# Selective scan, causal attention and top-2 gated experts over four images

A Trainium2 kernel in raw Bass, and a series of changes to it. Each change is traced through the code, then its result is given.

Each of the five engine programs runs a loop over NB = 4 images: group normalisation of u, a four-direction selective scan into acc, a layer norm with Gelu and residual into x1, causal attention, then four gated experts. The sync engine loads u, the group blocks gm_w (a view of xd), the attention weights and the expert weights, which pass through a ring of 3 slots. Many buffers are shared between phases: work holds da, dbu and h and later the attention operands, while t1, t2 and t3 serve softplus, layer norm and softmax. Every hand-over is a semaphore whose count only rises, with thresholds mostly built from the loop indices; the vector engine seeds scan_done, acc_done and pair_used so that the first passes find their slots free. The vector engine also waits on its own semaphores in many places where one of its instructions depends on an earlier one.

## The inputs

The reference program's inputs, by name, type and shape:

~~~text
x: float32 [4, 384, 32, 32]
L0_conv_x_proj_weight: float32 [4, 44, 384]
L0_conv_dt_projs_weight: float32 [4, 384, 12]
L0_conv_dt_projs_bias: float32 [4, 384]
L0_conv_A_logs: float32 [1536, 16]
L0_conv_Ds: float32 [1536]
L0_conv_ln_weight: float32 [384]
L0_conv_ln_bias: float32 [384]
L1_attn_Wq: float32 [384, 384]
L1_attn_Wk: float32 [384, 384]
L1_attn_Wv: float32 [384, 384]
L1_ffn_gate_w: float32 [384, 4]
L1_ffn_gate_b: float32 [4]
L1_ffn_w1: float32 [4, 384, 1536]
L1_ffn_b1: float32 [4, 1536]
L1_ffn_w2: float32 [4, 1536, 384]
L1_ffn_b2: float32 [4, 384]
~~~

## The kernel

This version passes the check below.

~~~python
from contextlib import ExitStack
import concourse.bass as bass
from concourse import mybir
F32 = mybir.dt.float32
BF16 = mybir.dt.bfloat16
ALU = mybir.AluOpType
ACT = mybir.ActivationFunctionType
AX = mybir.AxisListType
P = 128
NB, C, HH, WW = 4, 384, 32, 32
L = HH * WW
CT = C // P
HALF = 512
NH = L // HALF
K, N, R = 4, 16, 12
BC = 2 * N
TT = L // P
NE, HID = 4, 4 * C
PAIRS = HID // (2 * P)
GROUP = C // 32
EPS = 1e-5
MASKED = -1e30
RING = 3
SCALE = float(C) ** -0.5
DTB, ALOG, DSK, LNW, LNB, CHAN = 0, K, K + K * N, 2 * K + K * N, 2 * K + K * N + 1, 2 * K + K * N + 2
def build(nc, x, xpw, dtw, chan, wqkv, gate_w, gate_b, b1, b2, wpk, gmat, lower, out):
    with ExitStack() as ctx:
        def sb(name, shape, dt=F32):
            return ctx.enter_context(nc.sbuf_tensor(name, shape, dt))
        def sem(name):
            return ctx.enter_context(nc.semaphore(name))
        u = sb("u", [P, CT, L])
        dt = sb("dt", [P, 2, CT, L])
        dtu = sb("dtu", [P, CT, L])
        bcs = sb("bcs", [P, 2, L], BF16)
        xd = sb("xd", [P, L])
        t1 = sb("t1", [P, L])
        t2 = sb("t2", [P, L])
        t3 = sb("t3", [P, L])
        work = sb("work", [P, 3, CT, L])
        cbc = sb("cbc", [P, L])
        acc = sb("acc", [P, CT, L])
        x1 = sb("x1", [P, CT, L])
        xln = sb("xln", [P, CT, L])
        ring = sb("ring", [P, RING, CT * 2 * P + 2 * C])
        hid = sb("hid", [P, 2, 2, HALF])
        ytmp = sb("ytmp", [P, CT, HALF])
        gbc = sb("gbc", [P, HALF])
        small = sb("small", [P, L + C + NE * P + P])
        gt = small[0:NE, 0:L]
        b2_sb = small[0:NE, L:L + C]
        sel4 = small[0:NE, L + C:L + C + NE * P].rearrange("p (e n) -> p e n", e=NE)
        selc = small[0:NE, L + C + NE * P:]
        dtw_sb = small[3 * BC:3 * BC + R, 0:K * C].rearrange("p (k c) -> p k c", k=K)
        ident = sb("ident", [P, P])
        tri = sb("tri", [P, P])
        mean_w = sb("mean_w", [P, P])
        sel = sb("sel", [P, BC, P], BF16)
        xpw_sb = sb("xpw_sb", [P, CT, K, 3 * BC + R])
        ch = sb("ch", [P, CT, CHAN])
        nega = sb("nega", [P, CT, K * N])
        dsum = sb("dsum", [P, CT])
        b1_sb = sb("b1_sb", [P, NE * 2 * PAIRS])
        gw_sb = sb("gw_sb", [P, CT, NE])
        gb_sb = sb("gb_sb", [P, NE])
        low_sb = sb("low_sb", [P, NE, NE])
        bn = sb("bn", [P, CT, NH, 6])
        mv = sb("mv", [P, CT, 2])
        gmean = sb("gmean", [P, CT])
        gvar = sb("gvar", [P, CT])
        grstd = sb("grstd", [P, CT])
        rmax = sb("rmax", [P, 2])
        nbias = sb("nbias", [P, 2])
        rsum = sb("rsum", [P, 2])
        rinv = sb("rinv", [P, 2])
        gs = sb("gs", [P, TT, NE])
        gp = sb("gp", [P, TT, NE])
        gr = sb("gr", [P, TT])
        gi = sb("gi", [P, TT])
        cgt = sb("cgt", [P, TT, NE, NE])
        ceq = sb("ceq", [P, TT, NE, NE])
        rank = sb("rank", [P, TT, NE])
        eps_c = sb("eps_c", [P, 1])
        one_c = sb("one_c", [P, 1])
        ps = ctx.enter_context(nc.psum_tensor("ps", [P, 8 * HALF], F32))
        def banks(a, n=1):
            return ps[:, a * HALF:(a + n) * HALF]
        PB, PM, PH, PY = 0, 2, 3, 5
        BLOCKS = [(j, o) for j in range(CT) for o in range(CT) if abs(j - o) <= 1]
        gm_w = xd[:, 0:len(BLOCKS) * P].rearrange("p (g n) -> p g n", n=P)
        da, dbu, h = (work[:, i] for i in range(3))
        qt, kt = work[:, 0], work[:, 1]
        vv = work[:, 2].rearrange("p t l -> p (t l)").rearrange("p (s c) -> p s c", c=C)
        prob = [t1, t2]
        pt = t3
        wq_sb = ring[:].rearrange("p r n -> p (r n)")[:, 0:CT * 3 * C].rearrange("p (t m n) -> p t m n", t=CT, m=3)
        c_load = sem("const_loaded")
        b1_full = sem("first_biases_loaded")
        c_mem = sem("const_zeroed")
        c_pool = sem("const_built")
        c_exp = sem("const_exp")
        c_dve = sem("const_scaled")
        x_full = sem("x_loaded")
        xres_full = sem("residual_loaded")
        gn_step = sem("gn_step")
        gm_full = sem("group_blocks_loaded")
        gn_psum = sem("gn_psum")
        gn_ln = sem("gn_log")
        gn_rstd = sem("gn_rstd")
        u_ready = sem("u_normed")
        acc_init = sem("acc_started")
        misc_full = sem("misc_full")
        misc_free = sem("misc_free")
        split_step = sem("split_step")
        sp_exp = sem("softplus_exp")
        sp_ln = sem("softplus_log")
        sp_corr = sem("softplus_corrected")
        sp_one = sem("softplus_rounded")
        dt_step = sem("dt_step")
        b_full = sem("b_row_full")
        dbu_done = sem("dbu_done")
        da_done = sem("da_done")
        scan_done = sem("scan_done")
        hc_done = sem("hc_done")
        acc_done = sem("acc_done")
        ln_mean = sem("ln_mean")
        ln_cent = sem("ln_centred")
        ln_sq = sem("ln_squared")
        ln_var = sem("ln_var")
        ln_log = sem("ln_log")
        ln_rstd = sem("ln_rstd")
        ln_out = sem("ln_out")
        ssm_act = sem("ssm_activated")
        x1_ssm = sem("x1_from_scan")
        wq_full = sem("wqkv_loaded")
        qkv_full = sem("qkv_full")
        qkv_v = sem("qkv_copied_vector")
        qkv_s = sem("qkv_copied_scalar")
        s_full = sem("scores_full")
        sm_step = sem("softmax_step")
        p_exp = sem("probs_exp")
        p_norm = sem("probs_normed")
        pt_full = sem("probs_turned")
        pt_copy = sem("probs_copied")
        o_full = sem("attn_out_full")
        x1_attn = sem("x1_from_attention")
        g_full = sem("gate_scores_full")
        g_step = sem("gate_step")
        g_exp = sem("gate_exp")
        g_norm = sem("gate_normed")
        g_turn = sem("gate_turned")
        g_copy = sem("gate_copied")
        b2_full = sem("b2_full")
        b2_add = sem("b2_added")
        w_full = [sem(f"weights_loaded_{i}") for i in range(RING)]
        pair_used = sem("pair_used")
        l1_full = sem("hidden_full")
        gelu_done = sem("gelu_done")
        sel_copy = sem("expert_row_selected")
        gbc_full = sem("gate_row_full")
        gbc_copy = sem("gate_row_copied")
        y_read = sem("expert_out_read")
        x1_ffn = sem("x1_from_experts")
        out_done = sem("out_stored")
        CONST_LOADS = 7
        GN_STEPS, SPLIT_STEPS, GATE_STEPS = 13, 6, 14
        MISC_K = NH + CT * NH + 2 * N
        QKV = 2 * CT * NH + TT
        block = ctx.enter_context(nc.Block())
        def rev(ap, k):
            return ap[:, ::-1] if k >= 2 else ap
        def by_rows(ap, k):
            return ap.rearrange("p (w h) -> p h w", w=WW) if k % 2 else ap.rearrange("p (h w) -> p h w", w=WW)
        def rows(ap):
            return ap.rearrange("p (h w) -> p h w", w=WW)
        @block.sync
        def _(sp):
            for dst, src in (
                (xpw_sb[:], xpw.rearrange("(t p) k m -> p t k m", p=P)),
                (dtw_sb, dtw),
                (ch[:], chan.rearrange("(t p) m -> p t m", p=P)),
                (b2_sb, b2),
                (gw_sb[:], gate_w.rearrange("(t p) m -> p t m", p=P)),
                (gb_sb[:], gate_b), (low_sb[:], lower),
            ):
                sp.dma_start(dst, src).then_inc(c_load, 16)
            sp.dma_start(b1_sb[:], b1).then_inc(b1_full, 16)
            sp.dma_start(gm_w, gmat.rearrange("g p n -> p g n")).then_inc(gm_full, 16)
            with sp.Fori(0, NB) as b:
                sp.wait_ge(x1_ssm, b * CT)
                sp.dma_start(u[:], x[bass.ds(b, 1)].rearrange("b (t p) l -> p (b t) l", p=P)).then_inc(x_full, 16)
                sp.wait_ge(dt_step, b * (9 * K) + 9 * K)
                sp.dma_start(u[:], x[bass.ds(b, 1)].rearrange("b (t p) l -> p (b t) l", p=P)).then_inc(xres_full, 16)
                sp.wait_ge(pair_used, b * (NE * NH * PAIRS) + RING)
                sp.dma_start(wq_sb, wqkv.rearrange("(t p) m n -> p t m n", p=P)).then_inc(wq_full, 16)
                sp.wait_ge(qkv_full, b * QKV + QKV)
                sp.dma_start(gm_w, gmat.rearrange("g p n -> p g n")).then_inc(gm_full, 16)
                with sp.Fori(0, NE) as e:
                    for chunk in range(NH):
                        for p in range(PAIRS):
                            sp.wait_ge(pair_used, (b * NE + e) * (NH * PAIRS) + (chunk * PAIRS + p + 1))
                            sp.dma_start(ring[:, p % RING, :],
                                         wpk[bass.ds(e * PAIRS + p, 1)].rearrange("g p n -> p (g n)")
                                         ).then_inc(w_full[p % RING], 16)
                sp.wait_ge(x1_ffn, b * (NE * NH) + NE * NH)
                sp.dma_start(out[bass.ds(b, 1)].rearrange("b (t p) l -> p (b t) l", p=P), x1[:]).then_inc(out_done, 16)
            sp.wait_ge(out_done, 16 * NB)
            sp.wait_ge(gm_full, 16 * (NB + 1))
        @block.gpsimd
        def _(pool):
            for t, value in ((ident[:], 0.0), (tri[:], 0.0), (sel[:], 0.0), (sel4, 0.0), (mean_w[:], 1.0 / C),
                             (eps_c[:], EPS), (one_c[:], 1.0)):
                pool.memset(t, value).then_inc(c_mem, 1)
            pool.wait_ge(c_mem, 7)
            pool.affine_select(out=ident[:], in_=ident[:], compare_op=ALU.not_equal, fill=1.0, base=0,
                               pattern=[[-1, P]], channel_multiplier=1).then_inc(c_pool, 1)
            pool.affine_select(out=tri[:], in_=tri[:], compare_op=ALU.is_ge, fill=MASKED, base=0,
                               pattern=[[-1, P]], channel_multiplier=1).then_inc(c_pool, 1)
            pool.affine_select(out=sel4, in_=sel4, compare_op=ALU.not_equal, fill=1.0, base=0,
                               pattern=[[-1, NE], [0, P]], channel_multiplier=1).then_inc(c_pool, 1)
            for part in range(3):
                pool.affine_select(out=sel[:], in_=sel[:], compare_op=ALU.not_equal, fill=1.0, base=-BC * part,
                                   pattern=[[-1, BC], [0, P]], channel_multiplier=1).then_inc(c_pool, 1)
                pool.wait_ge(c_pool, 4 + part)
            with pool.Fori(0, NB) as b:
                for k in range(K):
                    kk = b * K + k
                    for j in range(CT):
                        d = dt[:, k % 2, j, :]
                        pool.wait_ge(sp_ln, kk * CT + (j + 1))
                        pool.wait_ge(sp_corr, kk * CT + (j + 1))
                        pool.tensor_tensor(t2[:], t2[:], t3[:], ALU.add).then_inc(dt_step, 1)
                        pool.wait_ge(dt_step, kk * 9 + (3 * j + 1))
                        pool.tensor_tensor(d, d, t2[:], ALU.add).then_inc(dt_step, 1)
                        pool.wait_ge(dt_step, kk * 9 + (3 * j + 2))
                        pool.tensor_tensor(dtu[:, j, :], d, u[:, j, :], ALU.mult).then_inc(dt_step, 1)
                    with pool.Fori(0, N) as n:
                        g = kk * N + n
                        for j in range(CT):
                            if j == 0:
                                pool.wait_ge(misc_free, kk * MISC_K + n * 2 + (NH + CT * NH + 2))
                            pool.wait_ge(scan_done, g * CT + (CT + j + 1))
                            pool.tensor_tensor(h[:, j, :], h[:, j, :], cbc[:], ALU.mult).then_inc(hc_done, 1)
        @block.scalar
        def _(act):
            act.wait_ge(c_load, 16 * CONST_LOADS)
            act.wait_ge(b1_full, 16)
            act.wait_ge(c_mem, 7)
            act.activation(nega[:], ch[:, :, ALOG:ALOG + K * N], ACT.Exp).then_inc(c_exp, 1)
            def norm(c, src):
                for j in range(CT):
                    act.wait_ge(ln_cent, c * CT + (j + 1))
                    act.activation(dbu[:, j, :], src[:, j, :], ACT.Square).then_inc(ln_sq, 1)
                act.wait_ge(ln_var, c + 1)
                act.activation(t1[:], banks(PH, 2), ACT.Ln, bias=eps_c[:, 0:1]).then_inc(ln_log, 1)
                act.wait_ge(ln_log, c + 1)
                act.activation(t1[:], t1[:], ACT.Exp, scale=-0.5).then_inc(ln_rstd, 1)
            with act.Fori(0, NB) as b:
                act.wait_ge(gn_psum, b * 2 + 2)
                act.activation(gvar[:], banks(PB)[:, CT:2 * CT], ACT.Ln, bias=eps_c[:, 0:1]).then_inc(gn_ln, 1)
                act.wait_ge(gn_ln, b + 1)
                act.activation(grstd[:], gvar[:], ACT.Exp, scale=-0.5).then_inc(gn_rstd, 1)
                for k in range(K):
                    kk = b * K + k
                    m = kk * MISC_K
                    for s in range(NH):
                        if s == 0:
                            act.wait_ge(split_step, kk * SPLIT_STEPS)
                        act.wait_ge(misc_full, m + (s + 1))
                        act.activation(xd[0:3 * BC + R, s * HALF:(s + 1) * HALF], banks(PM)[0:3 * BC + R, :],
                                       ACT.Copy).then_inc(misc_free, 1)
                    for j in range(CT):
                        act.wait_ge(dt_step, kk * 9 + 3 * j)
                        bias = ch[:, j, DTB + k:DTB + k + 1]
                        for s in range(NH):
                            act.wait_ge(misc_full, m + (NH + j * NH + s + 1))
                            act.activation(t1[:, s * HALF:(s + 1) * HALF], banks(PM), ACT.Abs, bias=bias)
                            act.activation(dt[:, k % 2, j, s * HALF:(s + 1) * HALF], banks(PM), ACT.Relu,
                                           bias=bias).then_inc(misc_free, 1)
                        act.wait_ge(misc_free, m + (NH + j * NH + 2))
                        act.activation(t1[:], t1[:], ACT.Exp, scale=-1.0).then_inc(sp_exp, 1)
                        act.wait_ge(sp_exp, kk * CT + (j + 1))
                        act.activation(t2[:], t1[:], ACT.Ln, bias=one_c[:, 0:1]).then_inc(sp_ln, 1)
                    act.wait_ge(dt_step, kk * 9 + 9)
                    with act.Fori(0, N) as n:
                        g = kk * N + n
                        for j in range(CT):
                            act.wait_ge(scan_done, g * CT + (j + 1))
                            act.wait_ge(c_dve, 2)
                            act.activation(by_rows(da[:, j, :], k), rows(dt[:, k % 2, j, :]), ACT.Exp,
                                           scale=nega[:, j, bass.ds(n + k * N, 1)]).then_inc(da_done, 1)
                            if j == 0:
                                for s in range(NH):
                                    if s == 0:
                                        act.wait_ge(hc_done, g * CT)
                                    act.wait_ge(misc_full, m + n * 2 + (NH + CT * NH + s + 1))
                                    act.activation(by_rows(cbc[:], k)[:, s * (HH // NH):(s + 1) * (HH // NH), :],
                                                   rows(banks(PM)), ACT.Copy).then_inc(misc_free, 1)
                norm(b * 3, acc)
                for j in range(CT):
                    act.wait_ge(ln_out, b * (3 * CT) + (j + 1))
                    act.activation(dbu[:, j, :], acc[:, j, :], ACT.Gelu, scale=ch[:, j, LNW:LNW + 1],
                                   bias=ch[:, j, LNB:LNB + 1]).then_inc(ssm_act, 1)
                norm(b * 3 + 1, xln)
                for i in range(1, QKV, 2):
                    act.wait_ge(qkv_full, b * QKV + (i + 1))
                    if i < 2 * CT * NH:
                        dst = (qt, kt)[i // (CT * NH)][:, i // NH % CT, (i % NH) * HALF:(i % NH + 1) * HALF]
                        src = banks(i % 8)
                    else:
                        dst, src = vv[:, i - 2 * CT * NH, :], banks(i % 8)[:, 0:C]
                    act.activation(dst, src, ACT.Copy).then_inc(qkv_s, 1)
                def turned(i):
                    w = (i + 1) * P
                    act.wait_ge(pt_full, b * TT + (i + 1))
                    if i >= 1:
                        act.wait_ge(o_full, b * TT + i)
                    act.activation(pt[:, 0:w], banks(4, 2)[:, 0:w], ACT.Copy).then_inc(pt_copy, 1)
                for i in range(TT):
                    w = (i + 1) * P
                    act.wait_ge(sm_step, b * (3 * TT) + 3 * (i + 1))
                    if i >= 2:
                        act.wait_ge(pt_full, b * TT + (i - 1))
                    act.activation(prob[i % 2][:, 0:w], banks(2 * (i % 2), 2)[:, 0:w], ACT.Exp, scale=SCALE,
                                   bias=nbias[:, i % 2:i % 2 + 1], accum_out=rsum[:, i % 2:i % 2 + 1]).then_inc(p_exp, 1)
                    if i >= 1:
                        turned(i - 1)
                turned(TT - 1)
                norm(b * 3 + 2, xln)
                act.wait_ge(g_step, b * GATE_STEPS + 3)
                act.activation(gp[:], gs[:], ACT.Exp).then_inc(g_exp, 1)
                act.wait_ge(g_turn, b + 1)
                act.activation(gt, banks(PY, 2)[0:NE, :], ACT.Copy).then_inc(g_copy, 1)
                for e in range(NE):
                    act.activation(selc, sel4[:, e, :],
                                   ACT.Copy).then_inc(sel_copy, 1)
                    for chunk in range(NH):
                        ec = (b * NE + e) * NH + chunk
                        for p in range(PAIRS):
                            for s in range(2):
                                if s == 0:
                                    act.wait_ge(pair_used, ec * PAIRS + (p + RING - 1))
                                act.wait_ge(l1_full, ec * (2 * PAIRS) + (2 * p + s + 1))
                                act.activation(hid[:, p % 2, s, :], banks(PH + s), ACT.Gelu,
                                               bias=b1_sb[:, (e * PAIRS + p) * 2 + s:(e * PAIRS + p) * 2 + s + 1]
                                               ).then_inc(gelu_done, 1)
                            if p == 0:
                                act.wait_ge(gbc_full, ec + 1)
                                act.activation(gbc[:], banks(PY), ACT.Copy).then_inc(gbc_copy, 1)
        @block.vector
        def _(dve):
            dve.sem_inc(scan_done, CT)
            dve.sem_inc(acc_done, CT)
            dve.sem_inc(pair_used, RING)
            dve.wait_ge(c_exp, 1)
            dve.tensor_scalar(nega[:], nega[:], -1.0, None, ALU.mult).then_inc(c_dve, 1)
            dve.tensor_reduce(dsum[:], ch[:, :, DSK:DSK + K], AX.X, ALU.add).then_inc(c_dve, 1)
            dve.wait_ge(c_dve, 2)
            def norm(c, src, dst):
                dve.wait_ge(ln_mean, c + 1)
                for j in range(CT):
                    dve.tensor_tensor(dst[:, j, :], src[:, j, :], banks(PB, 2), ALU.subtract).then_inc(ln_cent, 1)
                dve.wait_ge(ln_rstd, c + 1)
                for j in range(CT):
                    dve.tensor_tensor(dst[:, j, :], dst[:, j, :], t1[:], ALU.mult).then_inc(ln_out, 1)
            with dve.Fori(0, NB) as b:
                dve.wait_ge(x_full, b * 16 + 16)
                for j in range(CT):
                    for s in range(NH):
                        dve.bn_stats(bn[:, j, s, :], u[:, j, s * HALF:(s + 1) * HALF]).then_inc(gn_step, 1)
                g0 = b * GN_STEPS
                dve.wait_ge(gn_step, g0 + 6)
                dve.memset(gmean[:], 0.0)
                for j in range(CT):
                    dve.bn_aggr(mv[:, j, :], bn[:, j, :, :]).then_inc(gn_step, 1)
                dve.wait_ge(gn_psum, b * 2 + 1)
                dve.tensor_copy(gmean[:], banks(PB)[:, 0:CT]).then_inc(gn_step, 1)
                dve.wait_ge(gn_step, g0 + 10)
                dve.tensor_tensor(gvar[:], mv[:, :, 0], gmean[:], ALU.subtract).then_inc(gn_step, 1)
                dve.wait_ge(gn_step, g0 + 11)
                dve.tensor_tensor(gvar[:], gvar[:], gvar[:], ALU.mult).then_inc(gn_step, 1)
                dve.wait_ge(gn_step, g0 + 12)
                dve.tensor_tensor(mv[:, :, 1], mv[:, :, 1], gvar[:], ALU.add).then_inc(gn_step, 1)
                dve.wait_ge(gn_rstd, b + 1)
                for j in range(CT):
                    dve.tensor_scalar(u[:, j, :], u[:, j, :], gmean[:, j:j + 1], grstd[:, j:j + 1],
                                      ALU.subtract, ALU.mult).then_inc(u_ready, 1)
                for j in range(CT):
                    dve.wait_ge(u_ready, b * CT + (j + 1))
                    dve.tensor_scalar(acc[:, j, :], u[:, j, :], dsum[:, j:j + 1], None, ALU.mult).then_inc(acc_init, 1)
                for k in range(K):
                    kk = b * K + k
                    s0 = kk * SPLIT_STEPS
                    S, rows3 = bcs[:, k % 2, :], 3 * BC
                    dve.wait_ge(misc_free, kk * MISC_K + NH)
                    dve.tensor_copy(S[0:rows3], xd[0:rows3]).then_inc(split_step, 1)
                    dve.wait_ge(split_step, s0 + 1)
                    dve.tensor_tensor(t3[0:rows3], xd[0:rows3], S[0:rows3], ALU.subtract).then_inc(split_step, 1)
                    dve.wait_ge(split_step, s0 + 2)
                    dve.tensor_copy(S[BC:2 * BC], t3[BC:2 * BC]).then_inc(split_step, 1)
                    dve.tensor_copy(S[2 * BC:rows3], t3[2 * BC:rows3]).then_inc(split_step, 1)
                    dve.wait_ge(split_step, s0 + 4)
                    dve.tensor_tensor(t3[2 * BC:rows3], t3[2 * BC:rows3], S[2 * BC:rows3], ALU.subtract).then_inc(split_step, 1)
                    dve.wait_ge(split_step, s0 + 5)
                    dve.tensor_copy(S[2 * BC:rows3], t3[2 * BC:rows3]).then_inc(split_step, 1)
                    dve.wait_ge(split_step, s0 + 6)
                    for j in range(CT):
                        dve.wait_ge(sp_exp, kk * CT + (j + 1))
                        dve.wait_ge(dt_step, kk * 9 + 3 * j)
                        dve.tensor_scalar(t3[:], t1[:], 1.0, -1.0, ALU.add, ALU.add).then_inc(sp_one, 1)
                        dve.wait_ge(sp_one, kk * CT + (j + 1))
                        dve.tensor_tensor(t3[:], t1[:], t3[:], ALU.subtract).then_inc(sp_corr, 1)
                    def inputs(g, first=False):
                        for j in range(CT):
                            if j == 0:
                                if first:
                                    dve.wait_ge(dt_step, kk * 9 + 9)
                                dve.wait_ge(b_full, g + 1)
                            dve.wait_ge(scan_done, g * CT + (j + 1))
                            dve.tensor_tensor(by_rows(dbu[:, j, :], k), rows(dtu[:, j, :]), rows(banks(PB, 2)),
                                              ALU.mult).then_inc(dbu_done, 1)
                    def scans(g):
                        for j in range(CT):
                            dve.wait_ge(da_done, g * CT + (j + 1))
                            dve.wait_ge(dbu_done, g * CT + (j + 1))
                            dve.wait_ge(acc_done, g * CT + (j + 1))
                            dve.tensor_tensor_scan(rev(h[:, j, :], k), rev(da[:, j, :], k), rev(dbu[:, j, :], k),
                                                   0.0, ALU.mult, ALU.add).then_inc(scan_done, 1)
                    def sums(g):
                        for j in range(CT):
                            dve.wait_ge(hc_done, g * CT + (j + 1))
                            dve.tensor_tensor(rows(acc[:, j, :]), rows(acc[:, j, :]), by_rows(h[:, j, :], k),
                                              ALU.add).then_inc(acc_done, 1)
                    inputs(kk * N, True)
                    with dve.Fori(0, N - 1) as n:
                        g = kk * N + n
                        scans(g)
                        inputs(g + 1)
                        sums(g)
                    scans(kk * N + (N - 1))
                    sums(kk * N + (N - 1))
                norm(b * 3, acc, acc)
                dve.wait_ge(xres_full, b * 16 + 16)
                for j in range(CT):
                    dve.wait_ge(ssm_act, b * CT + (j + 1))
                    if j == 0:
                        dve.wait_ge(out_done, b * 16)
                    dve.tensor_tensor(x1[:, j, :], dbu[:, j, :], u[:, j, :], ALU.add).then_inc(x1_ssm, 1)
                norm(b * 3 + 1, x1, xln)
                for i in range(0, QKV, 2):
                    dve.wait_ge(qkv_full, b * QKV + (i + 1))
                    if i < 2 * CT * NH:
                        dst = (qt, kt)[i // (CT * NH)][:, i // NH % CT, (i % NH) * HALF:(i % NH + 1) * HALF]
                        src = banks(i % 8)
                    else:
                        dst, src = vv[:, i - 2 * CT * NH, :], banks(i % 8)[:, 0:C]
                    dve.tensor_copy(dst, src).then_inc(qkv_v, 1)
                def maximum(i):
                    w, s0, r = (i + 1) * P, b * (3 * TT), i % 2
                    sc = banks(2 * r, 2)
                    dve.wait_ge(s_full, b * TT + (i + 1))
                    dve.tensor_tensor(sc[:, i * P:w], sc[:, i * P:w], tri[:], ALU.add).then_inc(sm_step, 1)
                    dve.wait_ge(sm_step, s0 + (3 * i + 1))
                    dve.tensor_reduce(rmax[:, r:r + 1], sc[:, 0:w], AX.X, ALU.max).then_inc(sm_step, 1)
                    dve.wait_ge(sm_step, s0 + (3 * i + 2))
                    dve.tensor_scalar(nbias[:, r:r + 1], rmax[:, r:r + 1], -SCALE, None, ALU.mult).then_inc(sm_step, 1)
                def weights(i):
                    w, r = (i + 1) * P, i % 2
                    dve.wait_ge(p_exp, b * TT + (i + 1))
                    dve.reciprocal(rinv[:, r:r + 1], rsum[:, r:r + 1]).then_inc(p_norm, 1)
                    dve.wait_ge(p_norm, b * (2 * TT) + (2 * i + 1))
                    dve.tensor_scalar(prob[r][:, 0:w], prob[r][:, 0:w], rinv[:, r:r + 1], None, ALU.mult).then_inc(p_norm, 1)
                def attended(i):
                    dve.wait_ge(o_full, b * TT + (i + 1))
                    t = x1[:, :, i * P:(i + 1) * P]
                    dve.tensor_tensor(t, t, banks(6 + i % 2)[:, 0:C].rearrange("p (t n) -> p t n", t=CT),
                                      ALU.add).then_inc(x1_attn, 1)
                maximum(0)
                for i in range(TT):
                    if i + 1 < TT:
                        maximum(i + 1)
                    weights(i)
                    if i >= 1:
                        attended(i - 1)
                attended(TT - 1)
                norm(b * 3 + 2, x1, xln)
                g0 = b * GATE_STEPS
                count = [0]
                def step(ins):
                    count[0] += 1
                    ins.then_inc(g_step, 1)
                    dve.wait_ge(g_step, g0 + count[0])
                def each(ap):
                    return ap.unsqueeze(2).broadcast_to([P, TT, NE])
                dve.wait_ge(g_full, b + 1)
                step(dve.tensor_tensor(gs[:], banks(PM)[:, 0:TT * NE].rearrange("p (t e) -> p t e", e=NE),
                                       gb_sb[:].unsqueeze(1).broadcast_to([P, TT, NE]), ALU.add))
                step(dve.tensor_reduce(gr[:], gs[:], AX.X, ALU.max))
                step(dve.tensor_tensor(gs[:], gs[:], each(gr[:]), ALU.subtract))
                dve.wait_ge(g_exp, b + 1)
                step(dve.tensor_reduce(gr[:], gp[:], AX.X, ALU.add))
                step(dve.reciprocal(gi[:], gr[:]))
                step(dve.tensor_tensor(gp[:], gp[:], each(gi[:]), ALU.mult))
                other = gp[:].unsqueeze(2).broadcast_to([P, TT, NE, NE])
                own = gp[:].unsqueeze(3).broadcast_to([P, TT, NE, NE])
                step(dve.tensor_tensor(cgt[:], other, own, ALU.is_gt))
                step(dve.tensor_tensor(ceq[:], other, own, ALU.is_equal))
                step(dve.tensor_tensor(ceq[:], ceq[:], low_sb[:].unsqueeze(1).broadcast_to([P, TT, NE, NE]), ALU.mult))
                step(dve.tensor_tensor(cgt[:], cgt[:], ceq[:], ALU.add))
                step(dve.tensor_reduce(rank[:], cgt[:], AX.X, ALU.add))
                step(dve.scalar_tensor_tensor(out=gp[:], in0=rank[:], scalar=1.5, in1=gp[:], op0=ALU.is_lt, op1=ALU.mult))
                step(dve.tensor_reduce(gr[:], gp[:], AX.X, ALU.add))
                dve.tensor_scalar(gr[:], gr[:], 1e-9, None, ALU.add).then_inc(g_step, 1)
                assert count[0] + 1 == GATE_STEPS, count
                dve.wait_ge(g_step, g0 + GATE_STEPS)
                dve.reciprocal(gi[:], gr[:]).then_inc(g_norm, 1)
                dve.wait_ge(g_norm, b * 2 + 1)
                dve.tensor_tensor(gp[:], gp[:], each(gi[:]), ALU.mult).then_inc(g_norm, 1)
                for i in range(CT * NH):
                    dve.wait_ge(b2_full, b * (CT * NH) + (i + 1))
                    t = x1[:, i // NH, (i % NH) * HALF:(i % NH + 1) * HALF]
                    dve.tensor_tensor(t, t, banks((0, 1, 3, 4, 5, 6)[i]), ALU.add).then_inc(b2_add, 1)
                with dve.Fori(0, NE) as e:
                    for chunk in range(NH):
                        ec = (b * NE + e) * NH + chunk
                        dve.wait_ge(pair_used, ec * PAIRS + (PAIRS + RING))
                        dve.wait_ge(gbc_copy, ec + 1)
                        dve.wait_ge(x1_ffn, ec)
                        dve.tensor_tensor(ytmp[:], banks(PY, CT).rearrange("p (t n) -> p t n", t=CT),
                                          gbc[:].unsqueeze(1).broadcast_to([P, CT, HALF]), ALU.mult).then_inc(y_read, 1)
                        dve.wait_ge(y_read, ec + 1)
                        t = x1[:, :, chunk * HALF:(chunk + 1) * HALF]
                        dve.tensor_tensor(t, t, ytmp[:], ALU.add).then_inc(x1_ffn, 1)
        @block.tensor
        def _(pe):
            pe.wait_ge(c_load, 16 * CONST_LOADS)
            pe.wait_ge(c_pool, 6)
            def norm(c, src):
                for s in range(NH):
                    for j in range(CT):
                        mm = pe.matmul(banks(PB + s), mean_w[:], src[:, j, s * HALF:(s + 1) * HALF],
                                       start=(j == 0), stop=(j == CT - 1))
                mm.then_inc(ln_mean, 1)
                pe.wait_ge(ln_sq, c * CT + CT)
                for s in range(NH):
                    for j in range(CT):
                        mm = pe.matmul(banks(PH + s), mean_w[:], dbu[:, j, s * HALF:(s + 1) * HALF],
                                       start=(j == 0), stop=(j == CT - 1))
                mm.then_inc(ln_var, 1)
            with pe.Fori(0, NB) as b:
                pe.wait_ge(gm_full, b * 16 + 16)
                for stat in range(2):
                    pe.wait_ge(gn_step, b * GN_STEPS + (9, 13)[stat])
                    for o in range(CT):
                        near = [j for j in range(CT) if (j, o) in BLOCKS]
                        for j in near:
                            mm = pe.matmul(banks(PB)[:, stat * CT + o:stat * CT + o + 1], gm_w[:, BLOCKS.index((j, o)), :],
                                           mv[:, j, stat:stat + 1], start=(j == near[0]), stop=(j == near[-1]))
                    mm.then_inc(gn_psum, 1)
                for k in range(K):
                    kk = b * K + k
                    m = kk * MISC_K
                    if k == 0:
                        pe.wait_ge(u_ready, b * CT + CT)
                    for s in range(NH):
                        pe.wait_ge(misc_free, m + s)
                        for j in range(CT):
                            mm = pe.matmul(banks(PM)[0:3 * BC + R, :], xpw_sb[:, j, k, :],
                                           u[:, j, s * HALF:(s + 1) * HALF], start=(j == 0), stop=(j == CT - 1))
                        mm.then_inc(misc_full, 1)
                    for i in range(CT * NH):
                        j, s = i // NH, i % NH
                        pe.wait_ge(misc_free, m + (NH + i))
                        pe.matmul(banks(PM), dtw_sb[:, k, j * P:(j + 1) * P],
                                  xd[3 * BC:3 * BC + R, s * HALF:(s + 1) * HALF], start=True, stop=True
                                  ).then_inc(misc_full, 1)
                    S = bcs[0:3 * BC, k % 2, :]
                    with pe.Fori(0, N) as n:
                        pe.wait_ge(split_step, kk * SPLIT_STEPS + SPLIT_STEPS)
                        pe.wait_ge(dbu_done, (kk * N + n) * CT)
                        for s in range(NH):
                            mm = pe.matmul(banks(PB + s), sel[0:3 * BC, bass.ds(n, 1), :].rearrange("p a n -> p (a n)"),
                                           S[:, s * HALF:(s + 1) * HALF], start=True, stop=True)
                        mm.then_inc(b_full, 1)
                        for s in range(NH):
                            pe.wait_ge(misc_free, m + n * 2 + (NH + CT * NH + s))
                            pe.matmul(banks(PM), sel[0:3 * BC, bass.ds(n + N, 1), :].rearrange("p a n -> p (a n)"),
                                      S[:, s * HALF:(s + 1) * HALF], start=True, stop=True).then_inc(misc_full, 1)
                pe.wait_ge(acc_done, b * (K * N * CT) + (K * N * CT + CT))
                norm(b * 3, acc)
                pe.wait_ge(x1_ssm, b * CT + CT)
                norm(b * 3 + 1, x1)
                pe.wait_ge(wq_full, b * 16 + 16)
                pe.wait_ge(ln_out, b * (3 * CT) + 2 * CT)
                for i in range(QKV):
                    if i >= 8:
                        pe.wait_ge((qkv_v, qkv_s)[i % 2], b * (QKV // 2) + ((i - 8) // 2 + 1))
                    for c in range(CT):
                        if i < 2 * CT * NH:
                            which, o, s = i // (CT * NH), i // NH % CT, i % NH
                            mm = pe.matmul(banks(i % 8), wq_sb[:, c, which, o * P:(o + 1) * P],
                                           xln[:, c, s * HALF:(s + 1) * HALF], start=(c == 0), stop=(c == CT - 1))
                        else:
                            s = i - 2 * CT * NH
                            mm = pe.matmul(banks(i % 8)[:, 0:C], xln[:, c, s * P:(s + 1) * P],
                                           wq_sb[:, c, 2, :], start=(c == 0), stop=(c == CT - 1))
                    mm.then_inc(qkv_full, 1)
                pe.wait_ge(qkv_v, b * (QKV // 2) + QKV // 2)
                pe.wait_ge(qkv_s, b * (QKV // 2) + QKV // 2)
                def scores(i):
                    w = (i + 1) * P
                    if i >= 2:
                        pe.wait_ge(p_exp, b * TT + (i - 1))
                    for a in range(0, w, HALF):
                        z = min(w, a + HALF)
                        for c in range(CT):
                            mm = pe.matmul(banks(2 * (i % 2), 2)[:, a:z], qt[:, c, i * P:(i + 1) * P], kt[:, c, a:z],
                                           start=(c == 0), stop=(c == CT - 1))
                    mm.then_inc(s_full, 1)
                scores(0)
                for i in range(TT):
                    if i + 1 < TT:
                        scores(i + 1)
                    pe.wait_ge(p_norm, b * (2 * TT) + (2 * i + 2))
                    if i >= 1:
                        pe.wait_ge(pt_copy, b * TT + i)
                    for s in range(i + 1):
                        mm = pe.transpose(banks(4, 2)[:, s * P:(s + 1) * P], prob[i % 2][:, s * P:(s + 1) * P], ident[:])
                    mm.then_inc(pt_full, 1)
                    pe.wait_ge(pt_copy, b * TT + (i + 1))
                    if i >= 2:
                        pe.wait_ge(x1_attn, b * TT + (i - 1))
                    for o in range(CT):
                        for s in range(i + 1):
                            mm = pe.matmul(banks(6 + i % 2)[:, o * P:(o + 1) * P], vv[:, s, o * P:(o + 1) * P],
                                           pt[:, s * P:(s + 1) * P], start=(s == 0), stop=(s == i))
                    mm.then_inc(o_full, 1)
                pe.wait_ge(x1_attn, b * TT + TT)
                norm(b * 3 + 2, x1)
                pe.wait_ge(ln_out, b * (3 * CT) + 3 * CT)
                for t in range(TT):
                    for c in range(CT):
                        mm = pe.matmul(banks(PM)[:, t * NE:(t + 1) * NE], xln[:, c, t * P:(t + 1) * P], gw_sb[:, c, :],
                                       start=(c == 0), stop=(c == CT - 1))
                mm.then_inc(g_full, 1)
                pe.wait_ge(g_norm, b * 2 + 2)
                for t in range(TT):
                    mm = pe.transpose(banks(PY, 2)[0:NE, t * P:(t + 1) * P], gp[:, t, :], ident[:])
                mm.then_inc(g_turn, 1)
                pe.wait_ge(g_copy, b + 1)
                for i in range(CT * NH):
                    pe.matmul(banks((0, 1, 3, 4, 5, 6)[i]), b2_sb[:, i // NH * P:(i // NH + 1) * P],
                              gt[:, (i % NH) * HALF:(i % NH + 1) * HALF], start=True, stop=True).then_inc(b2_full, 1)
                with pe.Fori(0, NE) as e:
                    for chunk in range(NH):
                        ec = (b * NE + e) * NH + chunk
                        cols = slice(chunk * HALF, (chunk + 1) * HALF)
                        def first(p):
                            w1 = ring[:, p % RING, 0:CT * 2 * P].rearrange("p (t n) -> p t n", t=CT)
                            pe.wait_ge(w_full[p % RING], ec * (16 * PAIRS // RING) + 16 * (p // RING + 1))
                            pe.wait_ge(gelu_done, ec * (2 * PAIRS) + 2 * p)
                            for s in range(2):
                                for c in range(CT):
                                    mm = pe.matmul(banks(PH + s), w1[:, c, s * P:(s + 1) * P], xln[:, c, cols],
                                                   start=(c == 0), stop=(c == CT - 1))
                                mm.then_inc(l1_full, 1)
                        def second(p):
                            w2 = ring[:, p % RING, CT * 2 * P:].rearrange("p (t n) -> p t n", t=2)
                            if p == 0:
                                pe.wait_ge(gbc_copy, ec + 1)
                            pe.wait_ge(gelu_done, ec * (2 * PAIRS) + (2 * p + 2))
                            for o in range(CT):
                                for s in range(2):
                                    mm = pe.matmul(banks(PY + o), w2[:, s, o * P:(o + 1) * P], hid[:, p % 2, s, :],
                                                   start=(p == 0 and s == 0), stop=(p == PAIRS - 1 and s == 1))
                            mm.then_inc(pair_used, 1)
                        if chunk == 0:
                            pe.wait_ge(b2_add, b * (CT * NH) + CT * NH)
                        first(0)
                        pe.wait_ge(y_read, ec)
                        if chunk == 0:
                            pe.wait_ge(sel_copy, b * NE + e + 1)
                        pe.matmul(banks(PY), selc, gt[:, cols], start=True, stop=True).then_inc(gbc_full, 1)
                        for p in range(1, PAIRS):
                            first(p)
                            second(p - 1)
                        second(PAIRS - 1)
_INS = ["x", "xpw", "dtw", "chan", "wqkv", "gate_w", "gate_b", "b1", "b2", "wpk", "gmat", "lower"]
def kernel(**inputs):
    import numpy as np
    import concourse.bacc as bacc
    from concourse.bass_utils import run_bass_kernel_spmd
    a = {k: np.ascontiguousarray(v) for k, v in inputs.items()}
    proj = a["L0_conv_x_proj_weight"].transpose(2, 0, 1)
    rows = proj[:, :, R:]
    per_channel = [a["L0_conv_dt_projs_bias"].T,
                   a["L0_conv_A_logs"].reshape(K, C, N).transpose(1, 0, 2).reshape(C, K * N),
                   a["L0_conv_Ds"].reshape(K, C).T, a["L0_conv_ln_weight"][:, None], a["L0_conv_ln_bias"][:, None]]
    w1 = a["L1_ffn_w1"].reshape(NE, CT, P, PAIRS, 2 * P).transpose(0, 3, 2, 1, 4).reshape(NE * PAIRS, P, CT * 2 * P)
    w2 = a["L1_ffn_w2"].reshape(NE, PAIRS, 2, P, C).transpose(0, 1, 3, 2, 4).reshape(NE * PAIRS, P, 2 * C)
    groups = np.arange(C) // GROUP
    gmat = (groups[:, None] == groups[None]).astype(np.float32) / np.float32(GROUP)
    data = {
        "x": a["x"].reshape(NB, C, L),
        "xpw": np.concatenate([rows, rows, rows, proj[:, :, :R]], axis=2),
        "dtw": a["L0_conv_dt_projs_weight"].transpose(2, 0, 1),
        "chan": np.concatenate(per_channel, axis=1),
        "wqkv": np.stack([a["L1_attn_Wq"], a["L1_attn_Wk"], a["L1_attn_Wv"]], axis=1),
        "gate_w": a["L1_ffn_gate_w"],
        "gate_b": np.repeat(a["L1_ffn_gate_b"][None], P, axis=0),
        "b1": a["L1_ffn_b1"].reshape(NE, 2 * PAIRS, P).transpose(2, 0, 1).reshape(P, NE * 2 * PAIRS),
        "b2": a["L1_ffn_b2"],
        "wpk": np.concatenate([w1, w2], axis=2),
        "gmat": np.stack([gmat[j * P:(j + 1) * P, o * P:(o + 1) * P]
                          for j in range(CT) for o in range(CT) if abs(j - o) <= 1]),
        "lower": np.repeat(np.tril(np.ones((NE, NE), np.float32), -1)[None], P, axis=0),
    }
    nc = bacc.Bacc("TRN2", target_bir_lowering=False, num_devices=1)
    arrays, aps = {}, []
    for name in _INS:
        arr = np.ascontiguousarray(data[name])
        arrays[f"in_{name}"] = arr
        aps.append(nc.dram_tensor(f"in_{name}", arr.shape, mybir.dt.from_np(arr.dtype), kind="ExternalInput").ap())
    out = nc.dram_tensor("out_0", (NB, C, L), F32, kind="ExternalOutput").ap()
    build(nc, *aps, out)
    r = run_bass_kernel_spmd(nc, [arrays], core_ids=[0])
    return r.results[0]["out_0"].reshape(NB, C, HH, WW)
~~~

## The check

Each version is built for the chip and then run in the instruction-level simulator with its race detector on. The run must end, and the outputs must be finite and agree with the reference within bounds. A version can fail by a data race (a PSUM bank conflict among them), a semaphore race, a deadlock, NaN or inf, wrong values, a read of memory that it has not written, or a refusal by the build. The simulator fills memory that was never written with NaN and refuses most reads of bytes that still belong to an earlier tile.

## Change 1, to the kernel above

This one passes the check and is taken as given; a later change starts from it.

~~~diff
--- before.py
+++ after.py
@@ -162,7 +162,7 @@
         y_read = sem("expert_out_read")
         x1_ffn = sem("x1_from_experts")
         out_done = sem("out_stored")
-        CONST_LOADS = 7
+        CONST_LOADS = 8
         GN_STEPS, SPLIT_STEPS, GATE_STEPS = 13, 6, 14
         MISC_K = NH + CT * NH + 2 * N
         QKV = 2 * CT * NH + TT
@@ -179,22 +179,21 @@
                 (xpw_sb[:], xpw.rearrange("(t p) k m -> p t k m", p=P)),
                 (dtw_sb, dtw),
                 (ch[:], chan.rearrange("(t p) m -> p t m", p=P)),
-                (b2_sb, b2),
+                (b1_sb[:], b1), (b2_sb, b2),
                 (gw_sb[:], gate_w.rearrange("(t p) m -> p t m", p=P)),
                 (gb_sb[:], gate_b), (low_sb[:], lower),
             ):
                 sp.dma_start(dst, src).then_inc(c_load, 16)
-            sp.dma_start(b1_sb[:], b1).then_inc(b1_full, 16)
-            sp.dma_start(gm_w, gmat.rearrange("g p n -> p g n")).then_inc(gm_full, 16)
             with sp.Fori(0, NB) as b:
                 sp.wait_ge(x1_ssm, b * CT)
                 sp.dma_start(u[:], x[bass.ds(b, 1)].rearrange("b (t p) l -> p (b t) l", p=P)).then_inc(x_full, 16)
+                sp.dma_start(gm_w, gmat.rearrange("g p n -> p g n")).then_inc(gm_full, 16)
                 sp.wait_ge(dt_step, b * (9 * K) + 9 * K)
+                sp.wait_ge(acc_init, b * CT + CT)
                 sp.dma_start(u[:], x[bass.ds(b, 1)].rearrange("b (t p) l -> p (b t) l", p=P)).then_inc(xres_full, 16)
                 sp.wait_ge(pair_used, b * (NE * NH * PAIRS) + RING)
                 sp.dma_start(wq_sb, wqkv.rearrange("(t p) m n -> p t m n", p=P)).then_inc(wq_full, 16)
                 sp.wait_ge(qkv_full, b * QKV + QKV)
-                sp.dma_start(gm_w, gmat.rearrange("g p n -> p g n")).then_inc(gm_full, 16)
                 with sp.Fori(0, NE) as e:
                     for chunk in range(NH):
                         for p in range(PAIRS):
@@ -205,7 +204,6 @@
                 sp.wait_ge(x1_ffn, b * (NE * NH) + NE * NH)
                 sp.dma_start(out[bass.ds(b, 1)].rearrange("b (t p) l -> p (b t) l", p=P), x1[:]).then_inc(out_done, 16)
             sp.wait_ge(out_done, 16 * NB)
-            sp.wait_ge(gm_full, 16 * (NB + 1))
         @block.gpsimd
         def _(pool):
             for t, value in ((ident[:], 0.0), (tri[:], 0.0), (sel[:], 0.0), (sel4, 0.0), (mean_w[:], 1.0 / C),
@@ -244,7 +242,6 @@
         @block.scalar
         def _(act):
             act.wait_ge(c_load, 16 * CONST_LOADS)
-            act.wait_ge(b1_full, 16)
             act.wait_ge(c_mem, 7)
             act.activation(nega[:], ch[:, :, ALOG:ALOG + K * N], ACT.Exp).then_inc(c_exp, 1)
             def norm(c, src):
@@ -286,7 +283,6 @@
                         g = kk * N + n
                         for j in range(CT):
                             act.wait_ge(scan_done, g * CT + (j + 1))
-                            act.wait_ge(c_dve, 2)
                             act.activation(by_rows(da[:, j, :], k), rows(dt[:, k % 2, j, :]), ACT.Exp,
                                            scale=nega[:, j, bass.ds(n + k * N, 1)]).then_inc(da_done, 1)
                             if j == 0:
@@ -331,8 +327,8 @@
                 act.activation(gp[:], gs[:], ACT.Exp).then_inc(g_exp, 1)
                 act.wait_ge(g_turn, b + 1)
                 act.activation(gt, banks(PY, 2)[0:NE, :], ACT.Copy).then_inc(g_copy, 1)
-                for e in range(NE):
-                    act.activation(selc, sel4[:, e, :],
+                with act.Fori(0, NE) as e:
+                    act.activation(selc, sel4[:, bass.ds(e, 1), :].rearrange("p a n -> p (a n)"),
                                    ACT.Copy).then_inc(sel_copy, 1)
                     for chunk in range(NH):
                         ec = (b * NE + e) * NH + chunk
@@ -342,7 +338,7 @@
                                     act.wait_ge(pair_used, ec * PAIRS + (p + RING - 1))
                                 act.wait_ge(l1_full, ec * (2 * PAIRS) + (2 * p + s + 1))
                                 act.activation(hid[:, p % 2, s, :], banks(PH + s), ACT.Gelu,
-                                               bias=b1_sb[:, (e * PAIRS + p) * 2 + s:(e * PAIRS + p) * 2 + s + 1]
+                                               bias=b1_sb[:, bass.ds(e * (2 * PAIRS) + (2 * p + s), 1)]
                                                ).then_inc(gelu_done, 1)
                             if p == 0:
                                 act.wait_ge(gbc_full, ec + 1)
@@ -574,9 +570,9 @@
                         pe.matmul(banks(PM), dtw_sb[:, k, j * P:(j + 1) * P],
                                   xd[3 * BC:3 * BC + R, s * HALF:(s + 1) * HALF], start=True, stop=True
                                   ).then_inc(misc_full, 1)
+                    pe.wait_ge(split_step, kk * SPLIT_STEPS + SPLIT_STEPS)
                     S = bcs[0:3 * BC, k % 2, :]
                     with pe.Fori(0, N) as n:
-                        pe.wait_ge(split_step, kk * SPLIT_STEPS + SPLIT_STEPS)
                         pe.wait_ge(dbu_done, (kk * N + n) * CT)
                         for s in range(NH):
                             mm = pe.matmul(banks(PB + s), sel[0:3 * BC, bass.ds(n, 1), :].rearrange("p a n -> p (a n)"),
@@ -651,6 +647,7 @@
                 for i in range(CT * NH):
                     pe.matmul(banks((0, 1, 3, 4, 5, 6)[i]), b2_sb[:, i // NH * P:(i // NH + 1) * P],
                               gt[:, (i % NH) * HALF:(i % NH + 1) * HALF], start=True, stop=True).then_inc(b2_full, 1)
+                pe.wait_ge(b2_add, b * (CT * NH) + CT * NH)
                 with pe.Fori(0, NE) as e:
                     for chunk in range(NH):
                         ec = (b * NE + e) * NH + chunk
@@ -674,8 +671,6 @@
                                     mm = pe.matmul(banks(PY + o), w2[:, s, o * P:(o + 1) * P], hid[:, p % 2, s, :],
                                                    start=(p == 0 and s == 0), stop=(p == PAIRS - 1 and s == 1))
                             mm.then_inc(pair_used, 1)
-                        if chunk == 0:
-                            pe.wait_ge(b2_add, b * (CT * NH) + CT * NH)
                         first(0)
                         pe.wait_ge(y_read, ec)
                         if chunk == 0:
~~~

## Change 2, to the kernel above

~~~diff
--- before.py
+++ after.py
@@ -189,12 +189,13 @@
             with sp.Fori(0, NB) as b:
                 sp.wait_ge(x1_ssm, b * CT)
                 sp.dma_start(u[:], x[bass.ds(b, 1)].rearrange("b (t p) l -> p (b t) l", p=P)).then_inc(x_full, 16)
+                sp.dma_start(gm_w, gmat.rearrange("g p n -> p g n")).then_inc(gm_full, 16)
                 sp.wait_ge(dt_step, b * (9 * K) + 9 * K)
+                sp.wait_ge(acc_init, b * CT + CT)
                 sp.dma_start(u[:], x[bass.ds(b, 1)].rearrange("b (t p) l -> p (b t) l", p=P)).then_inc(xres_full, 16)
                 sp.wait_ge(pair_used, b * (NE * NH * PAIRS) + RING)
                 sp.dma_start(wq_sb, wqkv.rearrange("(t p) m n -> p t m n", p=P)).then_inc(wq_full, 16)
                 sp.wait_ge(qkv_full, b * QKV + QKV)
-                sp.dma_start(gm_w, gmat.rearrange("g p n -> p g n")).then_inc(gm_full, 16)
                 with sp.Fori(0, NE) as e:
                     for chunk in range(NH):
                         for p in range(PAIRS):
~~~

The change moves the in-loop gm_w load from after the qkv_full wait to just after the image's first u load, keeps the load before the loop, and adds an acc_init wait. Two things are to be checked: whether the first image's matmuls read gm_w only after every load issued into it has landed, and whether each gm_w load is ordered against the scalar engine's writes of xd.

Image 0 has two loads into `gm_w`: the one before the loop raises `gm_full` by 16, and the one after the `x_full` load raises it by 16 more, 32 in all. Between them the sync queue holds `sp.wait_ge(x1_ssm, b * CT)`, which asks for 0 at b = 0, and the issue of the `u` load. Both write columns 0 to 895 of `xd` on 128 partitions. The Trainium skill's DMA page orders two transfers only by a waited completion count, not by a shared queue, so the second load can write over one still in flight.

The reader shares the gap as a second fault: `pe.wait_ge(gm_full, b * 16 + 16)` asks for 16 of 32, which engines of both loads can fill together. The second load is issued ahead of any matmul, so write against write comes first.

The scalar engine's first write of `xd` follows `gn_psum` 2, which rests on that same 16. In image b the loads total 16(b + 2) against a wait for 16(b + 1), so its own load may still be landing.

Verdict: it fails with a data race.

Result: the version failed with a data race.

~~~text
RaceCondition: Single-core race (core 0)
WRITE(xd) without proper synchronization with prior op WRITE(xd) that updates group_blocks_loaded to 16, but this WRITE only waited on group_blocks_loaded >= 0. Both are SDMA packets (numbered per (queue, engine) ring, over the whole run, in the order their producers registered them): prior is packets on HWDGE queue of SP (qSPDynamicHW) engines 0,1,2,3,4,5,6,7,8,9,10,11,12,13,14,15 (#8 on engine 0); current is packets on HWDGE queue of SP (qSPDynamicHW) engines 0,1,2,3,4,5,6,7,8,9,10,11,12,13,14,15 (#10 on engine 0): same ring (engine 0), but no packet from #8 up to (not including) #10 carries [cut]
[cut]
~~~

## Change 3, to the kernel above

~~~diff
--- before.py
+++ after.py
@@ -286,7 +286,6 @@
                         g = kk * N + n
                         for j in range(CT):
                             act.wait_ge(scan_done, g * CT + (j + 1))
-                            act.wait_ge(c_dve, 2)
                             act.activation(by_rows(da[:, j, :], k), rows(dt[:, k % 2, j, :]), ACT.Exp,
                                            scale=nega[:, j, bass.ds(n + k * N, 1)]).then_inc(da_done, 1)
                             if j == 0:
@@ -331,8 +330,8 @@
                 act.activation(gp[:], gs[:], ACT.Exp).then_inc(g_exp, 1)
                 act.wait_ge(g_turn, b + 1)
                 act.activation(gt, banks(PY, 2)[0:NE, :], ACT.Copy).then_inc(g_copy, 1)
-                for e in range(NE):
-                    act.activation(selc, sel4[:, e, :],
+                with act.Fori(0, NE) as e:
+                    act.activation(selc, sel4[:, bass.ds(e, 1), :].rearrange("p a n -> p (a n)"),
                                    ACT.Copy).then_inc(sel_copy, 1)
                     for chunk in range(NH):
                         ec = (b * NE + e) * NH + chunk
@@ -342,7 +341,7 @@
                                     act.wait_ge(pair_used, ec * PAIRS + (p + RING - 1))
                                 act.wait_ge(l1_full, ec * (2 * PAIRS) + (2 * p + s + 1))
                                 act.activation(hid[:, p % 2, s, :], banks(PH + s), ACT.Gelu,
-                                               bias=b1_sb[:, (e * PAIRS + p) * 2 + s:(e * PAIRS + p) * 2 + s + 1]
+                                               bias=b1_sb[:, bass.ds(e * (2 * PAIRS) + (2 * p + s), 1)]
                                                ).then_inc(gelu_done, 1)
                             if p == 0:
                                 act.wait_ge(gbc_full, ec + 1)
~~~

The change drops the scalar engine's c_dve wait before the da Exp and turns its Python expert loop into a Fori that indexes sel4 and b1_sb with bass.ds. Two things are to be checked: whether another chain of waits orders the scaling of nega before that Exp, and whether selc is rewritten for the next expert only after the tensor engine's matmuls have read it.

`nega` is written by the scalar engine's Exp under `c_exp`, then scaled by the vector engine under `c_dve`. `dve.wait_ge(c_dve, 2)` holds the vector engine before its image loop, so the first `bn_stats` and every `gn_step` increment come after the scaled values. The tensor engine waits for `gn_step` 9 and 13 in image 0 and raises `gn_psum` twice. The scalar engine's `act.wait_ge(gn_psum, b * 2 + 2)` stands ahead of the k loop, so each `da` Exp follows the scaling; the seeded `scan_done` is not needed for that.

`selc` is written once per expert, raising `sel_copy` to b * 4 + e + 1, the tensor engine's threshold at chunk 0. Two matmuls per expert read it, one per chunk, each raising `gbc_full`. At p = 0 of chunk 1 the scalar engine waits for `ec + 1` = 2(4b + e) + 2, the count after both reads, and the copy for the next e comes later in its program. The Fori keeps these expressions, and `bass.ds(e, 1)` picks the same slice of `sel4`. The rewrite always follows both reads.

Verdict: it passes the check.

Result: the version passed the check.

## Change 4, on top of change 1

This one passes the check and is taken as given; some later changes start from it.

~~~diff
--- before.py
+++ after.py
@@ -95,7 +95,6 @@
         pt = t3
         wq_sb = ring[:].rearrange("p r n -> p (r n)")[:, 0:CT * 3 * C].rearrange("p (t m n) -> p t m n", t=CT, m=3)
         c_load = sem("const_loaded")
-        b1_full = sem("first_biases_loaded")
         c_mem = sem("const_zeroed")
         c_pool = sem("const_built")
         c_exp = sem("const_exp")
~~~

## Change 5, on top of change 4

~~~diff
--- before.py
+++ after.py
@@ -162,7 +162,7 @@
         x1_ffn = sem("x1_from_experts")
         out_done = sem("out_stored")
         CONST_LOADS = 8
-        GN_STEPS, SPLIT_STEPS, GATE_STEPS = 13, 6, 14
+        GN_STEPS, SPLIT_STEPS, GATE_STEPS = 12, 6, 14
         MISC_K = NH + CT * NH + 2 * N
         QKV = 2 * CT * NH + TT
         block = ctx.enter_context(nc.Block())
~~~

The change sets GN_STEPS, the per-image stride of the gn_step thresholds, to 12 instead of 13. Two things are to be checked: whether gn_step rises by exactly GN_STEPS in each image, and whether in later images the vector and tensor engines' gn_step waits still cover the bn_stats, bn_aggr and mv writes that they guard.

`gn_step` is raised by six `bn_stats` (3 values of j, 2 of s), three `bn_aggr`, one `tensor_copy` and three `tensor_tensor` instructions, 13 per image. With a stride of 12 the thresholds of image 0 are exact, since g0 = 0. Image 1 starts with the semaphore at 13 but with g0 = 12.

There `dve.wait_ge(gn_step, g0 + 6)` asks for 18, reached by 13 + 5, when five of the six `bn_stats` are done. The sixth writes `bn[:, 2, 1, :]`. `dve.bn_aggr(mv[:, j, :], bn[:, j, :, :])` at j = 2 reads both halves of `bn[:, 2]`, with nothing else waited on in between. The Trainium skill's Vector page says the drain between two of its instructions does not make a read after a write safe, so the third aggregate races with that write.

The tensor engine holds a second fault: it waits for 21, where three aggregates need 22, so `mv[:, 2]` is open too. That wait passes only once the second aggregate is done; the third sits directly behind it in the vector queue, so `bn` is met first.

Verdict: it fails with a data race.

Result: the version failed with a data race.

~~~text
RaceCondition: Single-core race (core 0)
READ(bn) without proper synchronization with prior op WRITE(bn) which is DVE instruction #769, but this READ is only synchronized with DVE instructions through #768.
Prior Instruction I-1577 : DVE BNStats out=[dt.float32@bn_set+30:[[36, 128], [1, 6]]] in=[dt.float32@u_set+2560:[[3072, 128], [1, 512]]]  update:S[gn_step]++1
Current Instruction I-1586 : DVE BNStatsAggregate out=[dt.float32@mv_set+4:[[6, 128], [1, 2]]] in=[dt.float32@bn_set+24:[[36, 128], [1, 12]]]  update:S[gn_step]++1
~~~

## Change 6, on top of change 4

~~~diff
--- before.py
+++ after.py
@@ -345,7 +345,6 @@
         @block.vector
         def _(dve):
             dve.sem_inc(scan_done, CT)
-            dve.sem_inc(acc_done, CT)
             dve.sem_inc(pair_used, RING)
             dve.wait_ge(c_exp, 1)
             dve.tensor_scalar(nega[:], nega[:], -1.0, None, ALU.mult).then_inc(c_dve, 1)
@@ -398,7 +397,6 @@
                     dve.tensor_tensor(t3[2 * BC:rows3], t3[2 * BC:rows3], S[2 * BC:rows3], ALU.subtract).then_inc(split_step, 1)
                     dve.wait_ge(split_step, s0 + 5)
                     dve.tensor_copy(S[2 * BC:rows3], t3[2 * BC:rows3]).then_inc(split_step, 1)
-                    dve.wait_ge(split_step, s0 + 6)
                     for j in range(CT):
                         dve.wait_ge(sp_exp, kk * CT + (j + 1))
                         dve.wait_ge(dt_step, kk * 9 + 3 * j)
@@ -411,14 +409,12 @@
                                 if first:
                                     dve.wait_ge(dt_step, kk * 9 + 9)
                                 dve.wait_ge(b_full, g + 1)
-                            dve.wait_ge(scan_done, g * CT + (j + 1))
                             dve.tensor_tensor(by_rows(dbu[:, j, :], k), rows(dtu[:, j, :]), rows(banks(PB, 2)),
                                               ALU.mult).then_inc(dbu_done, 1)
                     def scans(g):
                         for j in range(CT):
                             dve.wait_ge(da_done, g * CT + (j + 1))
                             dve.wait_ge(dbu_done, g * CT + (j + 1))
-                            dve.wait_ge(acc_done, g * CT + (j + 1))
                             dve.tensor_tensor_scan(rev(h[:, j, :], k), rev(da[:, j, :], k), rev(dbu[:, j, :], k),
                                                    0.0, ALU.mult, ALU.add).then_inc(scan_done, 1)
                     def sums(g):
@@ -520,7 +516,6 @@
                         ec = (b * NE + e) * NH + chunk
                         dve.wait_ge(pair_used, ec * PAIRS + (PAIRS + RING))
                         dve.wait_ge(gbc_copy, ec + 1)
-                        dve.wait_ge(x1_ffn, ec)
                         dve.tensor_tensor(ytmp[:], banks(PY, CT).rearrange("p (t n) -> p t n", t=CT),
                                           gbc[:].unsqueeze(1).broadcast_to([P, CT, HALF]), ALU.mult).then_inc(y_read, 1)
                         dve.wait_ge(y_read, ec + 1)
@@ -581,7 +576,7 @@
                             pe.wait_ge(misc_free, m + n * 2 + (NH + CT * NH + s))
                             pe.matmul(banks(PM), sel[0:3 * BC, bass.ds(n + N, 1), :].rearrange("p a n -> p (a n)"),
                                       S[:, s * HALF:(s + 1) * HALF], start=True, stop=True).then_inc(misc_full, 1)
-                pe.wait_ge(acc_done, b * (K * N * CT) + (K * N * CT + CT))
+                pe.wait_ge(acc_done, (b * K + K) * (N * CT))
                 norm(b * 3, acc)
                 pe.wait_ge(x1_ssm, b * CT + CT)
                 norm(b * 3 + 1, x1)
~~~

The change removes the vector engine's acc_done seed and several of its waits on its own semaphores, and rewrites the tensor engine's acc_done threshold. Two things are to be checked: whether the vector engine's accesses to acc, h, dbu, t3 and ytmp stay ordered without those waits, and whether (b * K + K) * (N * CT) is the acc_done count after the image's last sums.

`t3` serves two steps on the vector engine. The split ends with `dve.tensor_copy(S[2 * BC:rows3], t3[2 * BC:rows3])`, the sixth `split_step` increment, which reads partitions 64 to 95. The softplus step then opens with `dve.tensor_scalar(t3[:], t1[:], 1.0, -1.0, ALU.add, ALU.add)`, which writes all 128.

With the wait for `s0 + 6` gone, the last one on this semaphore is `s0 + 5`, which covers five of the six. The waits left before the write are `sp_exp`, which follows the scalar engine's Exp, and `dt_step`, which asks for 0 at kk = 0; neither follows the sixth copy. The Trainium skill's Vector page calls the drain a start-to-start gap, not a fence, so queue order does not replace the wait. The write of `t3` races with that read in the first k of image 0.

Second faults lie later: `inputs` rewrites `dbu` without `scan_done`, `scans` rewrites `h` without `acc_done`, and `ytmp` loses `x1_ffn`. The new `acc_done` threshold is right: unseeded, the count is 192(b + 1), which equals (4b + 4) * 48.

Verdict: it fails with a data race.

Result: the version failed with a data race.

~~~text
RaceCondition: Single-core race (core 0)
WRITE(t3) without proper synchronization with prior op READ(t3) which is DVE instruction #28, but this WRITE is only synchronized with DVE instructions through #27.
Prior Instruction I-1650 : DVE TensorCopy wait:S[split_step]>=R[DVE_tmp_1647] out=[dt.bfloat16@bcs_set+131072:[[2048, 32], [1, 1024]]] in=[dt.float32@t3_set+65536:[[1024, 32], [1, 1024]]]  update:S[split_step]++1
Current Instruction I-1659 : DVE TensorScalarPtr wait:S[dt_step]>=R[DVE_tmp_1656] out=[dt.float32@t3_set:[[1024, 128], [1, 1024]]] in=[dt.float32@t1_set:[[1024, 128], [1, 1024]], 1, -1] op0=AluOpType.add reverse0=False op1=AluOpType.add reverse1=False apply_transpose=False is_tensor_scalar_addr=False is_scalar_tensor_tensor=False is_tensor_tensor_scan=False negate_second_output=False  update:S[softplus_rounded]++1
~~~

## Change 7, to the kernel above

~~~diff
--- before.py
+++ after.py
@@ -342,7 +342,7 @@
                                     act.wait_ge(pair_used, ec * PAIRS + (p + RING - 1))
                                 act.wait_ge(l1_full, ec * (2 * PAIRS) + (2 * p + s + 1))
                                 act.activation(hid[:, p % 2, s, :], banks(PH + s), ACT.Gelu,
-                                               bias=b1_sb[:, (e * PAIRS + p) * 2 + s:(e * PAIRS + p) * 2 + s + 1]
+                                               bias=b1_sb[:, bass.ds(e * (2 * PAIRS) + (2 * p + s), 1)]
                                                ).then_inc(gelu_done, 1)
                             if p == 0:
                                 act.wait_ge(gbc_full, ec + 1)
@@ -574,9 +574,9 @@
                         pe.matmul(banks(PM), dtw_sb[:, k, j * P:(j + 1) * P],
                                   xd[3 * BC:3 * BC + R, s * HALF:(s + 1) * HALF], start=True, stop=True
                                   ).then_inc(misc_full, 1)
+                    pe.wait_ge(split_step, kk * SPLIT_STEPS + SPLIT_STEPS)
                     S = bcs[0:3 * BC, k % 2, :]
                     with pe.Fori(0, N) as n:
-                        pe.wait_ge(split_step, kk * SPLIT_STEPS + SPLIT_STEPS)
                         pe.wait_ge(dbu_done, (kk * N + n) * CT)
                         for s in range(NH):
                             mm = pe.matmul(banks(PB + s), sel[0:3 * BC, bass.ds(n, 1), :].rearrange("p a n -> p (a n)"),
~~~

The change writes the column of b1_sb in the expert Gelu with bass.ds and moves the tensor engine's split_step wait from inside the Fori over n to just before it. Two things are to be checked: whether one split_step wait per k covers every read of bcs in that loop, and whether the bass.ds offset selects the same b1_sb column for each e, p and s.

`split_step` rises by six for each k: copy, subtract, two copies, subtract, copy. The sixth is the last write of `bcs[:, k % 2, :]` for that k, so `kk * SPLIT_STEPS + SPLIT_STEPS` covers all of them. The count never falls, and the threshold does not contain n, so passing it once before the Fori covers all 16 passes, both the B and the C matmuls. The split of k + 1 goes to the other half. The split of k + 2 returns to this half only after `misc_free` counts its own `xd` copies. Those follow projection matmuls that the tensor engine issues after this loop, and the Trainium skill's PSUM page has matmuls complete in program order. The vector engine reaches its sixth increment without needing any pass of the loop, so the wait is met.

In the Gelu, e is still a Python integer. The old column is (6e + p) * 2 + s = 12e + 2p + s, and the new one is e * 12 + (2p + s). Both run from 0 to 47 over the 48 columns of `b1_sb`, one column wide.

Verdict: it passes the check.

Result: the version passed the check.
